# A change to a kernel

A Trainium2 kernel in raw Bass. Each change is traced through the code before it is run; then its result is given, and at the end why.

## The inputs

From the reference program:

~~~python
kernel_name = 'mk_seq_preln_d1_jaxref_r8_2855b1'
~~~

The reference program's inputs, by name, type and shape:

~~~text
L0_attn_x: float32 [1, 2048, 128]
L0_attn_Wq: float32 [128, 128]
L0_attn_Wk: float32 [128, 128]
L0_attn_Wv: float32 [128, 128]
L0_attn_Wo: float32 [128, 128]
L0_ffn_wqkv: float32 [2, 128, 1536]
L0_ffn_q_scale: float32 [2, 64]
L0_ffn_k_scale: float32 [2, 64]
L0_ffn_wo: float32 [2, 512, 128]
L0_ffn_ln_g: float32 [2, 128]
L0_ffn_ln_b: float32 [2, 128]
L0_ffn_w1: float32 [2, 128, 682]
L0_ffn_b1: float32 [2, 682]
L0_ffn_w2: float32 [2, 341, 128]
L0_ffn_b2: float32 [2, 128]
~~~

## The kernel

This version passes the check below. Parts that the changes do not touch are left out, as marked.

~~~python
from contextlib import ExitStack
import numpy as np
import concourse.bass as bass
from concourse import mybir
F32 = mybir.dt.float32
BF16 = mybir.dt.bfloat16
ALU = mybir.AluOpType
ACT = mybir.ActivationFunctionType
X_AXIS = mybir.AxisListType.X
P = 128
S = 2048
D = 128
T = S // P
BLK = 512
NB = S // BLK
TPB = BLK // P
H = 16
DH = D // H
PAIRS = H // 2
GROUPS = H // 4
HALF = 64
SPLIT = 6 * DH
# ... lines 23 to 28 left out
LH = 8
LD = 64
WIN = 64
INNER = LH * LD
HID = 341
HCH = (128, 128, 85)
LAYERS = 2
# ... lines 36 to 39 left out
def share(weights, steps):
# ... lines 41 to 44 left out
    ranges, n, at = [], 0, 0
# ... lines 46 to 52 left out
def build(nc, a, out):
    with ExitStack() as ctx:
        def sb(name, shape, dt=F32):
            return ctx.enter_context(nc.sbuf_tensor(name, shape, dt))
        keep = {
            "ps": ctx.enter_context(nc.psum_tensor("ps", [P, 8, BLK], F32)),
            "x": sb("x_rows", [P, T, D]),
            "ident": sb("ident", [P, P]),
            "identb": sb("identb", [P, P], BF16),
            "half": sb("minus_half", [P, 16]),
            "mv": sb("mean_var", [P, T, 2]),
            "rstd": sb("rstd", [P, T]),
            "stat": sb("stat", [P, T, 6]),
# ... lines 66 to 73 left out
def first_attention(nc, ctx, a, keep):
    def sb(name, shape, dt=F32):
        return ctx.enter_context(nc.sbuf_tensor(name, shape, dt))
    def sem(name):
        return ctx.enter_context(nc.semaphore(name))
    ps, x, ident, identb = keep["ps"], keep["x"], keep["ident"], keep["identb"]
    half, mv, rstd, stat = keep["half"], keep["mv"], keep["rstd"], keep["stat"]
# ... lines 81 to 93 left out
    part = sb("split_part", [P, 2, 2, 3, BLK], BF16)
# ... lines 95 to 100 left out
    s_x, s_w, s_rope, s_const = sem("x_loaded"), sem("weights_loaded"), sem("rope_loaded"), sem("const_loaded")
# ... lines 102 to 106 left out
    s_proj, s_v, s_vc = sem("projected"), sem("v_projected"), sem("v_copied")
# ... lines 108 to 114 left out
        both = range(2 * h, 2 * h + 2)
# ... lines 116 to 132 left out
    with nc.Block() as block:
        @block.sync
        def _(sp):
# ... lines 136 to 143 left out
            for par in range(2):
                at = HALF * par + SPLIT
# ... lines 146 to 151 left out
        def _(pool):
# ... lines 153 to 170 left out
        def _(dve):
# ... lines 172 to 208 left out
        def _(act):
            def copy_turned(b):
                act.wait_ge(s_xt, TPB * (b + 1))
                act.activation(xT[:, b * BLK:(b + 1) * BLK], ps[:, b % 2, :], ACT.Copy).then_inc(s_xtc, 1)
# ... lines 213 to 232 left out
        def _(pe):
            pe.wait_ge(s_const, 16 * 5)
            pe.wait_ge(s_w, 48)
            def turn(b):
                if b >= 2:
                    pe.wait_ge(s_xtc, b - 1)
                for j in range(TPB):
                    t = TPB * b + j
                    pe.wait_ge(s_xn, t + 1)
                    pe.transpose(ps[:, b % 2, j * P:(j + 1) * P], xn[:, t, :], ident[:, :]).then_inc(s_xt, 1)
# ... lines 243 to 262 left out
    OB, SM, RING = 4, 5, 3
    scale = float(DH) ** -0.5
# ... lines 265 to 267 left out
    s_st, s_e, s_av, s_oc = sem("scores"), sem("exps"), sem("values"), sem("out_copied")
# ... lines 269 to 293 left out
    with nc.Block() as block:
        @block.tensor
        def _(pe):
            def max_scores(k, n_unit):
# ... lines 298 to 302 left out
                last = c == t // TPB
                dst = ps[:, SM + n % RING, :]
# ... lines 305 to 309 left out
            def scores(k, kt, pr):
# ... lines 311 to 317 left out
                for par in range(2):
                    dst = ps[:, 2 * (n % 2) + par, 0:BLK - off]
# ... lines 320 to 364 left out
        def _(act):
            for k, (q, g) in enumerate(CHUNKS):
                for kt in range(n_steps(k)):
                    off = max(0, kt - TPB * q) * P
                    for pr in range(2):
                        n = 2 * (step_at[k] + kt) + pr
                        act.wait_ge(s_st, n + 1)
                        if n >= 4:
                            act.wait_ge(s_av, n // 2 - 1)
                        act.activation(probs[:, n // 2 % 2, pr, :, 0:BLK - off],
                                       ps[:, 2 * (n % 2):2 * (n % 2) + 2, 0:BLK - off], ACT.Exp,
                                       scale=scale).then_inc(s_e, 1)
        @block.vector
        def _(dve):
            def take_max(k, n):
# ... lines 380 to 382 left out
                at = 2 * par + pair % 2
# ... lines 384 to 395 left out
            def split_max(k):
                n = turn_slot[k]
                dve.wait_ge(s_sm, n + 1)
                turned = ps[0:4, SM + n % RING, :]
# ... lines 400 to 414 left out
        def _(sp):
            send_to_stacks(sp, 1)
            for k, (q, g) in enumerate(CHUNKS):
                sp.wait_ge(s_smr, turn_slot[k] + 1)
                for w in range(2):
                    for par in range(2):
                        at = HALF * par + SPLIT + w
                        sp.dma_start(qs[at:at + 1, q // 2, 2 * g:2 * g + 2, q % 2, :],
                                     mrow[2 * par:2 * par + 2, w, :]).then_inc(s_mrow[k % 2], 16)
            for k in (NC - 2, NC - 1):
                sp.wait_ge(s_mrow[k % 2], 64 * (k // 2 + 1))
def layers(nc, ctx, a, keep, out):
    def sb(name, shape, dt=F32):
        return ctx.enter_context(nc.sbuf_tensor(name, shape, dt))
    def sem(name):
        return ctx.enter_context(nc.semaphore(name))
    w = {
        "xs": sb("xs", [P, T, D]),
        "xa": sb("xa", [P, T, D]),
        "hT": sb("h_t", [P, WIN + S]),
        "wqkv": sb("wqkv", [P, LAYERS, 3 * INNER]),
        "wo": sb("wo_l", [P, LAYERS, INNER // P, D]),
        "w1": sb("w1", [P, LAYERS, 2 * HID]),
        "w2": sb("w2", [P, LAYERS, len(HCH), D]),
        "gb": sb("ln_gb", [P, LAYERS, 2]),
        "b1": sb("b1", [P, LAYERS, 2, len(HCH)]),
        "b2": sb("b2", [P, LAYERS, D]),
        "tab": sb("xpos_tab", [P, 2, T, 2, LD]),
        "qks": sb("qk_scale", [P, LAYERS, 2, LD]),
        "kT": sb("k_t", [P, INNER // P, WIN + S]),
# ... lines 445 to 447 left out
        "shift": sb("shift", [P, 2, P]),
        "work": keep["early"][:, :, :].rearrange("p n s -> p (n s)")[:, 0:7 * 1024],
    }
    outT, wo, pick, ps, ident = (keep[n] for n in ("early", "wo", "pick", "ps", "ident"))
# ... lines 452 to 454 left out
    xs, tab, qks = w["xs"], w["tab"], w["qks"]
    x, mv, rstd, stat, half = keep["x"], keep["mv"], keep["rstd"], keep["stat"], keep["half"]
# ... lines 457 to 459 left out
    s_pick, s_rd, s_on, s_ont, s_ontc, s_y, s_yadd = (sem(n) for n in (
        "picked", "rden_done", "o_normed", "o_turned", "o_turned_copied", "o_projected", "o_added"))
    with nc.Block() as block:
        @block.tensor
        def _(pe):
# ... lines 465 to 471 left out
            def turn(t):
                pe.wait_ge(s_on, t + 1)
                if t >= 2:
                    pe.wait_ge(s_ontc, t - 1)
                pe.transpose(ps[:, 2 + t % 2, 0:P], on[:, t % 2, :], ident[:, :]).then_inc(s_ont, 1)
# ... lines 477 to 490 left out
        def _(act):
            for t in range(T):
                act.wait_ge(s_ont, t + 1)
                if t >= 2:
                    act.wait_ge(s_y, t - 1)
                act.activation(onT[:, t % 2, :], ps[:, 2 + t % 2, 0:P],
                               ACT.Copy).then_inc(s_ontc, 1)
        @block.sync
        def _(sp):
# ... lines 500 to 513 left out
            for layer in range(LAYERS):
                sp.dma_start(w["wo"][:, layer, :, :], a["lwo"][layer].rearrange("(c p) n -> p c n", p=P)).then_inc(s_lw, 16)
                for c, rows in enumerate(HCH):
                    at = c * P
                    sp.dma_start(w["w2"][0:rows, layer, c, :], a["w2"][layer, at:at + rows, :]).then_inc(s_lw, 16)
            sp.wait_ge(s_lw, 16 * (7 + LAYERS * (1 + len(HCH))))
        @block.gpsimd
        def _(pool):
            pool.memset(w["hT"][:, 0:WIN + 1], 0.0).then_inc(s_zero, 1)
            pool.memset(w["kT"][:, :, 0:WIN], 0.0).then_inc(s_zero, 1)
# ... lines 524 to 527 left out
            pool.memset(w["v"][:, :, :, LD:LD + 1], 1.0).then_inc(s_zero, 1)
            pool.wait_ge(s_tab, 16 * 4)
            for b in range(NB):
                if b % 2 == 0:
                    scale_table(pool, w, 0, b // 2).then_inc(s_scaled, 1)
                tiles = slice(TPB * b, TPB * (b + 1))
                pool.wait_ge(s_stat, TPB * (b + 1))
                pool.tensor_scalar(rstd[:, tiles], mv[:, tiles, 1], 1e-5, None, ALU.add).then_inc(s_pool, 1)
                pool.wait_ge(s_pool, b + 1)
                pool.tensor_tensor(rstd[:, tiles], rstd[:, tiles], half[:, 0:TPB], ALU.pow).then_inc(s_rstd, 1)
# ... lines 538 to 540 left out
        def _(dve):
            def norm(t):
# ... lines 543 to 548 left out
                dve.tensor_tensor(on[:, t % 2, :].rearrange("p (h d) -> p h d", d=DH), got[:, :, 0:DH],
                                  rden[:, t % 2, :].unsqueeze(2).to_broadcast([P, H, DH]), ALU.mult).then_inc(s_on, 1)
            def add(t):
                dve.wait_ge(s_y, t + 1)
                dve.tensor_tensor(x[:, t, :], x[:, t, :], ps[:, 4 + t % 2, 0:D], ALU.add).then_inc(s_yadd, 1)
            def stats(t):
                dve.wait_ge(s_yadd, t + 1)
                dve.bn_stats(stat[:, t, :], x[:, t, :]).then_inc(s_dve, 1)
            def mean_var(t):
                dve.wait_ge(s_dve, t + 1)
                dve.bn_aggr(mv[:, t, :], stat[:, t, :]).then_inc(s_stat, 1)
            def layer_norm(t):
                dve.wait_ge(s_rstd, t // TPB + 1)
                dve.tensor_scalar(xs[:, t, :], x[:, t, :], mv[:, t, 0:1], rstd[:, t:t + 1],
                                  ALU.subtract, ALU.mult).then_inc(s_xs, 1)
            for i in range(T + 12):
                if i < T:
                    norm(i)
                for lag, step in ((3, add), (4, stats), (5, mean_var), (12, layer_norm)):
                    if 0 <= i - lag < T:
                        step(i - lag)
# ... lines 570 to 582 stand in the diff
        return ctx.enter_context(nc.sbuf_tensor(f"{name}_l{layer}", shape, F32))
    ps, ident, identb, half = keep["ps"], keep["ident"], keep["identb"], keep["half"]
    xs, xa, hT, kT, v, mask = w["xs"], w["xa"], w["hT"], w["kT"], w["v"], w["mask"]
    straight, exchanged = w["tab"][:, 0], w["tab"][:, 1]
    NH = 2 * LH
# ... lines 588 to 595 stand in the diff
    pb = sb("probs_b", [WIN, 2, HH, WIN])
    o = sb("out", [P, 2, INNER])
    oT = sb("out_t", [P, INNER])
    nmax = sb("nmax", [P, 2, HH])
    rden = sb("rden", [P, 2, HH])
    qpad = w["qpad"]
    QK, VB, SC, PA, PB, OB = 0, 2, 3, 5, 6, 7
    s_tx, s_h, s_qk, s_v, s_vc, s_sq, s_ss, s_clip, s_inv, s_hat, s_turned, s_plain, s_sum, s_t, s_tc = (
        sem(n) for n in ("x_turned", "h_ready", "qk_ready", "v_ready", "v_copied", "squares", "square_sums", "clipped",
                         "inverse_norms", "normalised", "exchanged_part", "straight_part", "rotated", "qk_turned",
                         "qk_copied"))
    s_s, s_nm, s_sub, s_e, s_pa, s_pb, s_pac, s_pbc, s_av, s_rd, s_o, s_ot, s_otc, s_y, s_xa = (
        sem(n) for n in ("w_scores", "w_max", "w_less_max", "w_exp", "w_turned_a", "w_turned_b", "w_copied_a",
# ... lines 609 to 619 stand in the diff
                sp.wait_ge(s_turned, 2 * T)
                for i in range(2):
                    sp.dma_start(w["tab"][:, i, :, :, :], a["xpos"][i]).then_inc(s_tab, 16)
        @block.tensor
# ... lines 624 to 668 stand in the diff
                    for j in range(2):
                        n = 2 * b + j
                        pe.matmul(bank[:, j, :], qpad[:, par, t % 2, n, :], kT[:, n, t * P:t * P + KEYS],
                                  start=j == 0, stop=False, skip_group_check=True)
                    m = mask[:, min(t, 1):min(t, 1) + 1, :].to_broadcast([P, 2, KEYS])
                    mm = pe.matmul(bank, identb[:, :], m, start=False, stop=True, skip_group_check=True)
                mm.then_inc(s_s, 1)
            def turn_probs(u):
                t, par = divmod(u, 2)
                pe.wait_ge(s_e, u + 1)
                if u >= 1:
                    pe.wait_ge(s_pac, u)
                if par == 0 and t >= 2:
                    pe.wait_ge(s_otc, t - 1)
                elif par == 0 and t == 1:
                    pe.wait_ge(s_pbc, u)
                elif par == 1 and t >= 2:
                    pe.wait_ge(s_xa, t - 1)
                elif par == 1:
# ... lines 688 to 695 left out
            def values(u):
                t, par = divmod(u, 2)
                pe.wait_ge(s_pac, u + 1)
                pe.wait_ge(s_pbc, u + 1)
                pe.wait_ge(s_vc, t + 2)
                if u >= 1:
                    pe.wait_ge(s_o, u)
                for n in range(HH):
                    cols = slice(n * (LD + 1), (n + 1) * (LD + 1))
                    pe.matmul(ps[:, OB, cols], pa[:, u % 2, n, :], v[:, t, 2 * n + par, :],
                              start=True, stop=False, skip_group_check=True)
                    mm = pe.matmul(ps[WIN:P, OB, cols], pb[:, u % 2, n, :], v[0:WIN, t + 1, 2 * n + par, :],
                                   start=False, stop=True, skip_group_check=True)
                mm.then_inc(s_av, 1)
            def turn_out(t):
                pe.wait_ge(s_o, 2 * t + 2)
                pe.wait_ge(s_pbc, min(2 * t + 4, U))
                if t >= 1:
                    pe.wait_ge(s_xa, t)
                for c in range(INNER // P):
                    mm = pe.transpose(ps[:, PB, c * P:(c + 1) * P], o[:, t % 2, c * P:(c + 1) * P], ident[:, :])
                mm.then_inc(s_ot, 1)
            def project_out(t):
                pe.wait_ge(s_otc, t + 1)
                pe.wait_ge(s_pbc, min(2 * t + 5, U))
                for c in range(INNER // P):
# ... lines 722 to 744 stand in the diff
                if 0 <= u - 1 < U:
                    turn_probs(u - 1)
                if i < T + 1:
# ... lines 748 to 755 stand in the diff
                act.wait_ge(s_tx, b + 1)
                at = WIN + b * BLK
                act.activation(hT[0:D // 2, at:at + BLK], ps[0:D // 2, VB, :], ACT.Copy).then_inc(s_h, 1)
                n = BLK if b < NB - 1 else BLK - 1
                act.activation(hT[D // 2:D, at + 1:at + 1 + n], ps[D // 2:D, VB, 0:n], ACT.Copy).then_inc(s_h, 1)
            def square(t):
# ... lines 762 to 783 stand in the diff
                act.activation(sub[:, u % 2, :, :], sub[:, u % 2, :, :], ACT.Exp, scale=8.0).then_inc(s_e, 1)
            def copy_probs(u):
                if u >= 2:
                    act.wait_ge(s_av, u - 1)
                act.wait_ge(s_pb, u + 1)
                act.activation(pb[:, u % 2].rearrange("p h q -> p (h q)"), ps[0:WIN, PB, 0:HH * WIN],
                               ACT.Copy).then_inc(s_pbc, 1)
                act.wait_ge(s_pa, u + 1)
                act.activation(pa[:, u % 2].rearrange("p h q -> p (h q)"), ps[:, PA, :], ACT.Copy).then_inc(s_pac, 1)
            def copy_out(t):
                act.wait_ge(s_ot, t + 1)
# ... lines 795 to 813 stand in the diff
                if 0 <= u - 1 < U:
                    copy_probs(u - 1)
                if 0 <= u < U:
# ... lines 817 to 822 stand in the diff
                pool.wait_ge(s_ss, t + 1)
                pool.tensor_scalar(norm[:, t % 2, 0, :], norm[:, t % 2, 0, :], 1e-24, None, ALU.max).then_inc(s_clip, 1)
                pool.wait_ge(s_clip, t + 1)
                if t >= 2:
                    pool.wait_ge(s_hat, t - 1)
                pool.tensor_tensor(norm[:, t % 2, 1, :], norm[:, t % 2, 0, :], half[:, :], ALU.pow).then_inc(s_inv, 1)
            def plain_part(t):
                pool.wait_ge(s_hat, t + 1)
                if t >= 2:
                    pool.wait_ge(s_sum, t - 1)
                pool.tensor_tensor(heads(plain[:, t % 2, :]), heads(hat[:, t % 2, :]),
                                   straight[:, t].unsqueeze(2).to_broadcast([P, 2, LH, LD]), ALU.mult).then_inc(s_plain, 1)
            for t in range(T):
                inverse_norm(t)
                plain_part(t)
            if layer + 1 < LAYERS:
                pool.wait_ge(s_tab, 32)
# ... lines 840 to 845 stand in the diff
                dve.wait_ge(s_sq, t + 1)
                if t >= 2:
                    dve.wait_ge(s_inv, t - 1)
                dve.tensor_reduce(norm[:, t % 2, 0, :], sq.rearrange("p (h d) -> p h d", d=LD), X_AXIS,
                                  ALU.add).then_inc(s_ss, 1)
# ... lines 851 to 858 stand in the diff
                dve.wait_ge(s_hat, t + 1)
                for k in range(2):
                    a, b = k * LD // 2, (1 - k) * LD // 2
                    dve.tensor_tensor(heads(turned[:, t % 2, :])[:, :, :, b:b + LD // 2],
                                      heads(hat[:, t % 2, :])[:, :, :, a:a + LD // 2],
                                      exchanged[:, t, :, a:a + LD // 2].unsqueeze(2).to_broadcast([P, 2, LH, LD // 2]),
                                      ALU.mult).then_inc(s_turned, 1)
            def rotate(t):
                dve.wait_ge(s_turned, 2 * t + 2)
                dve.wait_ge(s_plain, t + 1)
                dve.tensor_tensor(hat[:, t % 2, :], turned[:, t % 2, :], plain[:, t % 2, :], ALU.add).then_inc(s_sum, 1)
            def less_max(u):
                dve.wait_ge(s_s, u + 1)
                got = ps[:, SC:SC + 2, 0:2 * KEYS].rearrange("p b (h k) -> p b h k", h=2)
                dve.tensor_reduce(nmax[:, u % 2, :].rearrange("p (b h) -> p b h", b=2), got, X_AXIS, ALU.max,
                                  negate=True).then_inc(s_nm, 1)
                dve.wait_ge(s_nm, u + 1)
                if u >= 2:
                    dve.wait_ge(s_pa, u - 1)
                dve.tensor_tensor(sub[:, u % 2].rearrange("p (b h) k -> p b h k", b=2), got,
                                  nmax[:, u % 2, :].rearrange("p (b h) -> p b h", b=2).unsqueeze(3)
                                  .to_broadcast([P, 2, 2, KEYS]), ALU.add).then_inc(s_sub, 1)
            def divide(u):
                t, par = divmod(u, 2)
                dve.wait_ge(s_av, u + 1)
                got = ps[:, OB, 0:HH * (LD + 1)].rearrange("p (h d) -> p h d", d=LD + 1)
                dve.reciprocal(rden[:, u % 2, :], got[:, :, LD]).then_inc(s_rd, 1)
                dve.wait_ge(s_rd, u + 1)
                if t >= 2:
                    dve.wait_ge(s_ot, t - 1)
                dve.tensor_tensor(o[:, t % 2, :].rearrange("p (h a d) -> p h a d", a=2, d=LD)[:, :, par, :],
                                  got[:, :, 0:LD], rden[:, u % 2, :].unsqueeze(2).to_broadcast([P, HH, LD]),
                                  ALU.mult).then_inc(s_o, 1)
# ... lines 892 to 996 stand in the diff
                dve.wait_ge(s_sh, b + 1)
                for j in range(TPB):
                    dve.bn_stats(stat[:, j, 1, :], ps[:, SH, j * D // 2:(j + 1) * D // 2]).then_inc(s_st, 1)
# ... lines 1000 to 1006 stand in the diff
                for j in range(TPB):
                    t = TPB * b + j
                    dve.tensor_scalar(hn[:, j, 0:D // 2], xa[:, t, 0:D // 2], mv[:, t, 0:1], rstd[:, t:t + 1],
                                      ALU.subtract, ALU.mult).then_inc(s_hn, 1)
                    dve.tensor_scalar(hn[:, j, D // 2:D], ps[:, SH, j * D // 2:(j + 1) * D // 2], mv[:, t, 0:1],
                                      rstd[:, t:t + 1], ALU.subtract, ALU.mult).then_inc(s_hn, 1)
            def product(b, c):
                n = C * b + c
# ... lines 1015 to 1095 stand in the diff
    c["ident"] = np.eye(P, dtype=f32)
    c["identb"] = np.eye(P, dtype=bf16)
    ahead = np.where(np.arange(P)[None, :] > np.arange(P)[:, None], NEG, 0.0)
    c["mask_q"] = ahead.astype(bf16)
    c["mask_k"] = np.ascontiguousarray(ahead.T).astype(bf16)
# ... lines 1101 to 1110 left out
    rows = np.arange(P) // PAIRS % DH
    c["rope"] = np.stack([np.cos(ang)[:, rows].T, (np.sin(ang) * sign)[:, rows].T]).astype(f32)
    inv = (1.0 / np.power(10000.0, np.arange(0, LD, 2, dtype=f32).astype(np.float64) / LD).astype(f32)).astype(f32)
# ... lines 1114 to 1118 left out
    both = [np.concatenate([m, m], axis=1) for m in (np.cos(ang), np.sin(ang), grow)]
    sign = np.where(np.arange(LD) < LD // 2, 1.0, -1.0)
    tabs = []
    for m in (both[0], both[1] * sign):
        qk = np.stack([m * both[2], m / both[2]], axis=1)
# ... lines 1124 to 1126 left out
    hidden = (j > i) | (j < i - WIN)
# ... lines 1128 to 1130 left out
def kernel(L0_attn_x, L0_attn_Wq, L0_attn_Wk, L0_attn_Wv, L0_attn_Wo, L0_ffn_wqkv, L0_ffn_q_scale, L0_ffn_k_scale,
# ... lines 1132 to 1136 left out
    turned = order // DH * DH + (order % DH + DH // 2) % DH
# ... lines 1138 to 1145 left out
    b1 = np.zeros((P, LAYERS, 2, len(HCH)), np.float32)
    for c, rows in enumerate(HCH):
# ... lines 1148 to 1159 left out
~~~

## The check

Each version is built for the chip and then run in the instruction-level simulator with its race detector on. The run must end, and the outputs must be finite and agree with the reference within bounds. A version can fail by a data race, a semaphore race, a deadlock, NaN or inf, wrong values, a read of memory that it has not written, or a refusal by the build. The simulator fills memory that was never written with NaN and refuses most reads of bytes that still belong to an earlier tile.

## Change 1, to the kernel above

~~~diff
--- before.py
+++ after.py
@@ -570,13 +570,11 @@
             dve.wait_ge(s_xs, T)
     for layer in range(LAYERS):
         with ExitStack() as part:
-            layer_attention(nc, part, a, keep, w, layer)
-        with ExitStack() as part:
-            feed_forward(nc, part, keep, w, layer, out)
+            run_layer(nc, part, a, keep, w, layer, out)
 def scale_table(pool, w, layer, i):
     t4 = w["tab"][:, i, :, :, :]
     return pool.tensor_tensor(t4, t4, w["qks"][:, layer, :, :].unsqueeze(1).to_broadcast([P, T, 2, LD]), ALU.mult)
-def layer_attention(nc, ctx, a, keep, w, layer):
+def run_layer(nc, ctx, a, keep, w, layer, out):
     def sem(name):
         return ctx.enter_context(nc.semaphore(f"{name}_{layer}"))
     def sb(name, shape):
@@ -588,8 +586,8 @@
     HH = LH // 2
     U = 2 * T
     LAG = 3
-    work = w["work"][:, :].rearrange("p (n f) -> p n f", n=7)
-    sq, hat, turned, plain = work[:, 0, :], work[:, 1:3, :], work[:, 3:5, :], work[:, 5:7, :]
+    rows7 = w["work"][:, :].rearrange("p (n f) -> p n f", n=7)
+    sq, hat, turned, plain = rows7[:, 0, :], rows7[:, 1:3, :], rows7[:, 3:5, :], rows7[:, 5:7, :]
     norm = sb("norms", [P, 2, 2, NH])
     sub = sb("less_max", [P, 2, HH, KEYS])
     pa = sb("probs_a", [P, 2, HH, P])
@@ -609,11 +607,36 @@
                          "w_copied_b", "w_values", "w_rden", "w_out", "w_out_turned", "w_out_copied", "w_projected",
                          "w_added"))
     s_tab, s_scaled = sem("w_tables_in"), sem("w_tables_scaled")
+    def qk_bank(t):
+        return SC if t == 1 else QK
     def heads(ap):
         return ap.rearrange("p (i h d) -> p i h d", i=2, d=LD)
-    ROUNDS = T + LAG + 3
+    shift, x, rstd, mv = w["shift"], keep["x"], keep["rstd"], keep["mv"]
+    stat = ctx.enter_context(nc.sbuf_tensor(f"stat_{layer}", [P, TPB, 2, 6], F32))
+    work = w["work"]
+    hn = work[:, 0:TPB * D].rearrange("p (t c) -> p t c", t=TPB)
+    hnT = work[:, 512:512 + 2 * BLK].rearrange("p (b s) -> p b s", b=2)
+    gate = work[:, 1536:1536 + 2 * BLK].rearrange("p (b s) -> p b s", b=2)
+    hid = work[:, 2560:2560 + 2 * 3 * BLK].rearrange("p (b c s) -> p b c s", b=2, c=3)
+    res = work[:, 5632:5632 + 2 * TPB * D].rearrange("p (b t c) -> p b t c", b=2, t=TPB)
+    SH, HB, HID_BANK, YB = 0, 1, 2, 6
+    last = layer == LAYERS - 1
+    C = len(HCH)
+    s_sh, s_st, s_mv, s_eps, s_rs, s_hn, s_ht, s_htc, s_ag, s_gate, s_hid, s_down, s_x = (
+        sem(n) for n in ("f_shifted", "f_stats", "f_mean_var", "f_eps", "f_rstd", "f_normed", "f_turned", "f_copied",
+                         "f_hidden", "f_gate", "f_product", "f_out", "f_added"))
+    s_store, s_res, s_bias = sem("stored"), sem("f_residual"), sem("f_bias_in")
+    ROUNDS = T + LAG + 2
     with nc.Block() as block:
-        if layer + 1 < LAYERS:
+        if last:
+            @block.sync
+            def _(sp):
+                for b in range(NB):
+                    sp.wait_ge(s_x, b + 1)
+                    sp.dma_start(out[b * BLK:(b + 1) * BLK, :].rearrange("(t p) c -> p t c", p=P),
+                                 x[:, TPB * b:TPB * (b + 1), :]).then_inc(s_store, 16)
+                sp.wait_ge(s_store, 16 * NB)
+        else:
             @block.sync
             def _(sp):
                 sp.wait_ge(s_plain, T)
@@ -624,45 +647,51 @@
         def _(pe):
             def turn_x(b):
                 if b >= 1:
-                    pe.wait_ge(s_vc, TPB * (b - 1) + 1)
+                    pe.wait_ge(s_vc, TPB * (b - 1) + 2)
                 for j in range(TPB):
                     mm = pe.transpose(ps[:, VB, j * P:(j + 1) * P], xs[:, TPB * b + j, :], ident[:, :])
                 mm.then_inc(s_tx, 1)
             def project(t):
                 pe.wait_ge(s_h, 2 * (t // TPB + 1))
                 if t >= 2:
-                    pe.wait_ge(s_tc, 3 * (t - 1))
-                elif t == 1:
-                    pe.wait_ge(s_hat, 1)
-                    pe.wait_ge(s_sq, 1)
+                    read = t if t >= 3 else 1
+                    pe.wait_ge(s_hat, read)
+                    pe.wait_ge(s_sq, read)
                 at = WIN + t * P
                 for i in range(2):
-                    mm = pe.matmul(ps[:, QK + i, :], hT[:, at:at + P],
+                    mm = pe.matmul(ps[:, qk_bank(t) + i, :], hT[:, at:at + P],
                                    w["wqkv"][:, layer, i * INNER:(i + 1) * INNER], start=True, stop=True)
                 mm.then_inc(s_qk, 1)
-            def turn(t):
-                pe.wait_ge(s_sum, t + 1)
-                pe.wait_ge(s_hat, min(t + 2, T))
-                pe.wait_ge(s_sq, min(t + 2, T))
-                if t == T - 1:
-                    pe.wait_ge(s_tc, 3 * t)
-                for n in range(2 * INNER // P):
-                    mm = pe.transpose(ps[:, QK + n // 4, n % 4 * P:(n % 4 + 1) * P],
-                                      hat[:, t % 2, n * P:(n + 1) * P], ident[:, :])
+            def turn(t, i):
+                if i == 0:
+                    pe.wait_ge(s_sum, t + 1)
+                    pe.wait_ge(s_vc, min(t + 2, T + 1))
+                    if t % TPB == 0 and t // TPB + 1 < NB:
+                        pe.wait_ge(s_h, 2 * (t // TPB + 2))
+                    if t == T - 1:
+                        pe.wait_ge(s_tc, 3 * t)
+                else:
+                    pe.wait_ge(s_tc, 3 * t + 2)
+                for n in range(INNER // P):
+                    mm = pe.transpose(ps[:, VB, n * P:(n + 1) * P],
+                                      hat[:, t % 2, i * INNER + n * P:i * INNER + (n + 1) * P], ident[:, :])
                 mm.then_inc(s_t, 1)
             def project_values(t):
                 rows = P if t < T else WIN
                 pe.wait_ge(s_h, 2 * min(t // TPB + 1, NB))
-                if t % TPB == 1 and t // TPB + 1 < NB:
-                    pe.wait_ge(s_h, 2 * (t // TPB + 2))
                 if t >= 1:
                     pe.wait_ge(s_vc, t)
+                if t >= 2:
+                    pe.wait_ge(s_tc, 3 * (t - 1))
                 pe.matmul(ps[0:rows, VB, :], hT[:, t * P:t * P + rows], w["wqkv"][:, layer, 2 * INNER:3 * INNER],
                           start=True, stop=True).then_inc(s_v, 1)
             def scores(u):
                 t, par = divmod(u, 2)
                 if u >= 1:
                     pe.wait_ge(s_sub, u)
+                else:
+                    pe.wait_ge(s_hat, 2)
+                    pe.wait_ge(s_sq, 2)
                 pe.wait_ge(s_tc, 3 * (t + 1))
                 for b in range(2):
                     bank = ps[:, SC + b, 0:2 * KEYS].rearrange("p (h k) -> p h k", h=2)
@@ -722,23 +751,76 @@
                     mm = pe.matmul(ps[:, PB, 0:D], oT[:, c * P:(c + 1) * P], w["wo"][:, layer, c, :],
                                    start=c == 0, stop=c == INNER // P - 1)
                 mm.then_inc(s_y, 1)
+            def shift_tokens(b):
+                pe.wait_ge(s_xa, TPB * (b + 1))
+                if b >= 1:
+                    pe.wait_ge(s_hn, 2 * TPB * b)
+                else:
+                    pe.wait_ge(s_hat, T)
+                    pe.wait_ge(s_sq, T)
+                for j in range(TPB):
+                    t = TPB * b + j
+                    dst = ps[:, SH, j * D // 2:(j + 1) * D // 2]
+                    mm = pe.matmul(dst, shift[:, 0, :], xa[:, t, D // 2:D], start=True, stop=t == 0)
+                    if t >= 1:
+                        mm = pe.matmul(dst, shift[:, 1, :], xa[:, t - 1, D // 2:D], start=False, stop=True)
+                mm.then_inc(s_sh, 1)
+            def turn_normed(b):
+                pe.wait_ge(s_hn, 2 * TPB * (b + 1))
+                if b >= 1:
+                    pe.wait_ge(s_htc, b)
+                for j in range(TPB):
+                    mm = pe.transpose(ps[:, HB, j * P:(j + 1) * P], hn[:, j, :], ident[:, :])
+                mm.then_inc(s_ht, 1)
+            def hidden(b, c):
+                n = C * b + c
+                rows = HCH[c]
+                pe.wait_ge(s_htc, b + 1)
+                if n == 0:
+                    pe.wait_ge(s_vc, T + 1)
+                    pe.wait_ge(s_tc, 3 * T)
+                    pe.wait_ge(s_sub, U)
+                elif n == 1:
+                    pe.wait_ge(s_pac, U)
+                if n >= 2:
+                    pe.wait_ge(s_hid, n - 1)
+                for i in range(2):
+                    at = i * HID + c * P
+                    mm = pe.matmul(ps[0:rows, HID_BANK + 2 * (n % 2) + i, :], w["w1"][:, layer, at:at + rows], hnT[:, b % 2, :],
+                                   start=True, stop=True)
+                mm.then_inc(s_ag, 1)
+            def project_down(b):
+                pe.wait_ge(s_hid, C * (b + 1))
+                if b >= 2:
+                    pe.wait_ge(s_x, b - 1)
+                else:
+                    pe.wait_ge(s_xa, T)
+                for j in range(TPB):
+                    for c, rows in enumerate(HCH):
+                        mm = pe.matmul(ps[:, YB + b % 2, j * D:(j + 1) * D], hid[0:rows, b % 2, c, j * P:(j + 1) * P],
+                                       w["w2"][0:rows, layer, c, :], start=c == 0, stop=c == C - 1)
+                mm.then_inc(s_down, 1)
             turn_x(0)
             for i in range(ROUNDS):
                 u = 2 * (i - LAG)
                 if 0 <= u < U:
                     scores(u)
-                if i % TPB == 1 and i // TPB + 1 < NB:
-                    turn_x(i // TPB + 1)
                 if 0 <= i - 2 < T:
-                    turn(i - 2)
+                    turn(i - 2, 0)
                 if 0 <= u - 1 < U:
                     turn_probs(u - 1)
                 if i < T:
                     project(i)
                 if 0 <= u - 2 < U:
                     values(u - 2)
+                if 0 <= i - 2 < T:
+                    turn(i - 2, 1)
+                if i == T + 3:
+                    turn_normed(0)
                 if 0 <= u - 4 < U:
                     turn_out(u // 2 - 2)
+                if i == T + 4:
+                    hidden(0, 0)
                 u += 1
                 if 0 <= u < U:
                     scores(u)
@@ -748,8 +830,25 @@
                     project_values(i)
                 if 0 <= u - 2 < U:
                     values(u - 2)
+                if i % TPB == 1 and i // TPB + 1 < NB:
+                    turn_x(i // TPB + 1)
                 if 0 <= u - 5 < U:
                     project_out(u // 2 - 2)
+                if i in (T + 2, T + 3):
+                    shift_tokens(i - T - 2)
+            for b in range(NB + 1):
+                if 0 < b < NB:
+                    hidden(b, 0)
+                if b >= 1:
+                    project_down(b - 1)
+                if b < NB:
+                    hidden(b, 1)
+                if b + 1 < NB:
+                    turn_normed(b + 1)
+                if b + 2 < NB:
+                    shift_tokens(b + 2)
+                if b < NB:
+                    hidden(b, 2)
         @block.scalar
         def _(act):
             def copy_h(b):
@@ -762,22 +861,24 @@
                 act.wait_ge(s_qk, t + 1)
                 if t >= 1:
                     act.wait_ge(s_ss, t)
-                act.activation(sq, ps[:, QK:QK + 2, :].rearrange("p a b -> p (a b)"), ACT.Square).then_inc(s_sq, 1)
+                act.activation(sq, ps[:, qk_bank(t):qk_bank(t) + 2, :].rearrange("p a b -> p (a b)"), ACT.Square).then_inc(s_sq, 1)
             def copy_values(t):
                 rows = P if t < T else WIN
                 act.wait_ge(s_v, t + 1)
                 act.activation(v[0:rows, t, :, 0:LD], ps[0:rows, VB, :].rearrange("p (h d) -> p h d", d=LD),
                                ACT.Copy).then_inc(s_vc, 1)
-            def copy_qk(t):
-                act.wait_ge(s_t, t + 1)
+            def copy_q(t):
+                act.wait_ge(s_t, 2 * t + 1)
                 if t >= 2:
                     act.wait_ge(s_s, 2 * (t - 1))
-                at = WIN + t * P
                 for par in range(2):
                     rows = slice(HALF * par, HALF * (par + 1))
                     act.activation(qpad[rows, par, t % 2, :, :],
-                                   ps[rows, QK, :].rearrange("p (n q) -> p n q", q=P), ACT.Copy).then_inc(s_tc, 1)
-                act.activation(kT[:, :, at:at + P], ps[:, QK + 1, :].rearrange("p (n q) -> p n q", q=P),
+                                   ps[rows, VB, :].rearrange("p (n q) -> p n q", q=P), ACT.Copy).then_inc(s_tc, 1)
+            def copy_k(t):
+                act.wait_ge(s_t, 2 * t + 2)
+                at = WIN + t * P
+                act.activation(kT[:, :, at:at + P], ps[:, VB, :].rearrange("p (n q) -> p n q", q=P),
                                ACT.Copy).then_inc(s_tc, 1)
             def exp(u):
                 act.wait_ge(s_sub, u + 1)
@@ -795,19 +896,41 @@
                 if t >= 1:
                     act.wait_ge(s_y, t)
                 act.activation(oT[:, :], ps[:, PB, :], ACT.Copy).then_inc(s_otc, 1)
+            def copy_normed(b):
+                act.wait_ge(s_ht, b + 1)
+                if b == 0:
+                    act.wait_ge(s_ss, T)
+                elif b == 1:
+                    act.wait_ge(s_t, 2 * T)
+                if b >= 2:
+                    act.wait_ge(s_ag, C * (b - 1))
+                act.activation(hnT[:, b % 2, :], ps[:, HB, :], ACT.Identity, bias=w["gb"][:, layer, 1:2],
+                               scale=w["gb"][:, layer, 0:1]).then_inc(s_htc, 1)
+            def gelu(b, c):
+                n = C * b + c
+                rows = HCH[c]
+                act.wait_ge(s_ag, n + 1)
+                if n == 0:
+                    act.wait_ge(s_t, 2 * T)
+                if n >= 2:
+                    act.wait_ge(s_hid, n - 1)
+                act.activation(gate[0:rows, n % 2, :], ps[0:rows, HID_BANK + 2 * (n % 2) + 1, :], ACT.Gelu,
+                               bias=w["b1"][0:rows, layer, 1, c:c + 1]).then_inc(s_gate, 1)
             copy_h(0)
             for i in range(ROUNDS):
                 u = 2 * (i - LAG)
-                if i % TPB == 1 and i // TPB + 1 < NB:
-                    copy_h(i // TPB + 1)
                 if 0 <= i - 2 < T:
-                    copy_qk(i - 2)
+                    copy_q(i - 2)
                 if 0 <= u - 1 < U:
                     copy_probs(u - 1)
                 if 0 <= u < U:
                     exp(u)
                 if i < T:
                     square(i)
+                if 0 <= i - 2 < T:
+                    copy_k(i - 2)
+                if i == T + 3:
+                    copy_normed(0)
                 if 0 <= u - 4 < U:
                     copy_out(u // 2 - 2)
                 u += 1
@@ -817,6 +940,14 @@
                     exp(u)
                 if i < T + 1:
                     copy_values(i)
+                if i % TPB == 1 and i // TPB + 1 < NB:
+                    copy_h(i // TPB + 1)
+            for b in range(NB):
+                gelu(b, 0)
+                gelu(b, 1)
+                if b + 1 < NB:
+                    copy_normed(b + 1)
+                gelu(b, 2)
         @block.gpsimd
         def _(pool):
             def inverse_norm(t):
@@ -840,6 +971,23 @@
                 for i in range(2):
                     scale_table(pool, w, layer + 1, i).then_inc(s_scaled, 1)
                 pool.wait_ge(s_scaled, 2)
+            for b in range(NB):
+                tiles = slice(TPB * b, TPB * (b + 1))
+                pool.wait_ge(s_mv, TPB * (b + 1))
+                pool.tensor_scalar(mv[:, tiles, 1], mv[:, tiles, 1], 1e-5, None, ALU.add).then_inc(s_eps, 1)
+                pool.wait_ge(s_eps, b + 1)
+                pool.tensor_tensor(rstd[:, tiles], mv[:, tiles, 1], half[:, 0:TPB], ALU.pow).then_inc(s_rs, 1)
+                if b >= 2:
+                    pool.wait_ge(s_x, b - 1)
+                else:
+                    pool.wait_ge(s_sum, T)
+                ins = pool.tensor_tensor(res[:, b % 2, :, :], xa[:, tiles, :],
+                                         w["b2"][:, layer, :].unsqueeze(1).to_broadcast([P, TPB, D]), ALU.add)
+                if last:
+                    ins.then_inc(s_bias, 1)
+                    pool.wait_ge(s_bias, b + 1)
+                    ins = pool.tensor_tensor(res[:, b % 2, :, :], res[:, b % 2, :, :], x[:, tiles, :], ALU.add)
+                ins.then_inc(s_res, 1)
         @block.vector
         def _(dve):
             def sums(t):
@@ -851,8 +999,8 @@
             def normalise(t):
                 dve.wait_ge(s_inv, t + 1)
                 if t >= 2:
-                    dve.wait_ge(s_t, t - 1)
-                qk = ps[:, QK:QK + 2, :].rearrange("p i (h d) -> p (i h) d", d=LD)
+                    dve.wait_ge(s_t, 2 * (t - 1))
+                qk = ps[:, qk_bank(t):qk_bank(t) + 2, :].rearrange("p i (h d) -> p (i h) d", d=LD)
                 dve.tensor_tensor(hat[:, t % 2, :].rearrange("p (h d) -> p h d", d=LD), qk,
                                   norm[:, t % 2, 1, :].unsqueeze(2).to_broadcast([P, NH, LD]), ALU.mult).then_inc(s_hat, 1)
             def exchange(t):
@@ -892,105 +1040,7 @@
             def add(t):
                 dve.wait_ge(s_y, t + 1)
                 dve.tensor_tensor(xa[:, t, :], xs[:, t, :], ps[:, PB, 0:D], ALU.add).then_inc(s_xa, 1)
-            for i in range(ROUNDS):
-                u = 2 * (i - LAG)
-                if 0 <= i - 1 < T:
-                    exchange(i - 1)
-                if 0 <= u < U:
-                    less_max(u)
-                if i < T:
-                    sums(i)
-                if 0 <= u - 2 < U:
-                    divide(u - 2)
-                u += 1
-                if 0 <= i - 1 < T:
-                    rotate(i - 1)
-                if 0 <= u < U:
-                    less_max(u)
-                if 0 <= u - 2 < U:
-                    divide(u - 2)
-                if i < T:
-                    normalise(i)
-                if 0 <= u - 5 < U:
-                    add(u // 2 - 2)
-def feed_forward(nc, ctx, keep, w, layer, out):
-    def sem(name):
-        return ctx.enter_context(nc.semaphore(f"{name}_{layer}"))
-    ps, ident, half, x, rstd, mv = (keep[n] for n in ("ps", "ident", "half", "x", "rstd", "mv"))
-    xs, xa, shift = w["xs"], w["xa"], w["shift"]
-    stat = ctx.enter_context(nc.sbuf_tensor(f"stat_{layer}", [P, TPB, 2, 6], F32))
-    work = w["work"]
-    hn = work[:, 0:TPB * D].rearrange("p (t c) -> p t c", t=TPB)
-    hnT = work[:, 512:512 + 2 * BLK].rearrange("p (b s) -> p b s", b=2)
-    gate = work[:, 1536:1536 + 2 * BLK].rearrange("p (b s) -> p b s", b=2)
-    hid = work[:, 2560:2560 + 2 * 3 * BLK].rearrange("p (b c s) -> p b c s", b=2, c=3)
-    res = work[:, 5632:5632 + 2 * TPB * D].rearrange("p (b t c) -> p b t c", b=2, t=TPB)
-    SH, HB, YB = 4, 5, 6
-    last = layer == LAYERS - 1
-    C = len(HCH)
-    s_sh, s_st, s_mv, s_eps, s_rs, s_hn, s_ht, s_htc, s_ag, s_gate, s_hid, s_y, s_x = (
-        sem(n) for n in ("f_shifted", "f_stats", "f_mean_var", "f_eps", "f_rstd", "f_normed", "f_turned", "f_copied",
-                         "f_hidden", "f_gate", "f_product", "f_out", "f_added"))
-    s_store, s_res, s_bias = sem("stored"), sem("f_residual"), sem("f_bias_in")
-    with nc.Block() as block:
-        @block.tensor
-        def _(pe):
-            def shift_tokens(b):
-                if b >= 1:
-                    pe.wait_ge(s_hn, 2 * TPB * b)
-                for j in range(TPB):
-                    t = TPB * b + j
-                    dst = ps[:, SH, j * D // 2:(j + 1) * D // 2]
-                    mm = pe.matmul(dst, shift[:, 0, :], xa[:, t, D // 2:D], start=True, stop=t == 0)
-                    if t >= 1:
-                        mm = pe.matmul(dst, shift[:, 1, :], xa[:, t - 1, D // 2:D], start=False, stop=True)
-                mm.then_inc(s_sh, 1)
-            def turn(b):
-                pe.wait_ge(s_hn, 2 * TPB * (b + 1))
-                if b >= 1:
-                    pe.wait_ge(s_htc, b)
-                for j in range(TPB):
-                    mm = pe.transpose(ps[:, HB, j * P:(j + 1) * P], hn[:, j, :], ident[:, :])
-                mm.then_inc(s_ht, 1)
-            def hidden(b, c):
-                n = C * b + c
-                rows = HCH[c]
-                pe.wait_ge(s_htc, b + 1)
-                if n >= 2:
-                    pe.wait_ge(s_hid, n - 1)
-                for i in range(2):
-                    at = i * HID + c * P
-                    mm = pe.matmul(ps[0:rows, 2 * (n % 2) + i, :], w["w1"][:, layer, at:at + rows], hnT[:, b % 2, :],
-                                   start=True, stop=True)
-                mm.then_inc(s_ag, 1)
-            def down(b):
-                pe.wait_ge(s_hid, C * (b + 1))
-                if b >= 2:
-                    pe.wait_ge(s_x, b - 1)
-                for j in range(TPB):
-                    for c, rows in enumerate(HCH):
-                        mm = pe.matmul(ps[:, YB + b % 2, j * D:(j + 1) * D], hid[0:rows, b % 2, c, j * P:(j + 1) * P],
-                                       w["w2"][0:rows, layer, c, :], start=c == 0, stop=c == C - 1)
-                mm.then_inc(s_y, 1)
-            shift_tokens(0)
-            turn(0)
-            shift_tokens(1)
-            for b in range(NB + 1):
-                if b < NB:
-                    hidden(b, 0)
-                if b >= 1:
-                    down(b - 1)
-                if b < NB:
-                    hidden(b, 1)
-                if b + 1 < NB:
-                    turn(b + 1)
-                if b + 2 < NB:
-                    shift_tokens(b + 2)
-                if b < NB:
-                    hidden(b, 2)
-        @block.vector
-        def _(dve):
-            def stats(b):
+            def shift_stats(b):
                 n = 2 * TPB * b
                 for j in range(TPB):
                     dve.bn_stats(stat[:, j, 0, :], xa[:, TPB * b + j, 0:D // 2]).then_inc(s_st, 1)
@@ -1000,7 +1050,7 @@
                 for j in range(TPB):
                     dve.wait_ge(s_st, n + TPB + j + 1)
                     dve.bn_aggr(mv[:, TPB * b + j, :], stat[:, j, :, :].rearrange("p a b -> p (a b)")).then_inc(s_mv, 1)
-            def normalise(b):
+            def normalise_shifted(b):
                 dve.wait_ge(s_rs, b + 1)
                 if b >= 1:
                     dve.wait_ge(s_ht, b)
@@ -1015,81 +1065,55 @@
                 rows = HCH[c]
                 dve.wait_ge(s_gate, n + 1)
                 if b >= 2:
-                    dve.wait_ge(s_y, b - 1)
-                dve.scalar_tensor_tensor(out=hid[0:rows, b % 2, c, :], in0=ps[0:rows, 2 * (n % 2), :],
+                    dve.wait_ge(s_down, b - 1)
+                dve.scalar_tensor_tensor(out=hid[0:rows, b % 2, c, :], in0=ps[0:rows, HID_BANK + 2 * (n % 2), :],
                                          scalar=w["b1"][0:rows, layer, 0, c:c + 1], in1=gate[0:rows, n % 2, :],
                                          op0=ALU.add, op1=ALU.mult).then_inc(s_hid, 1)
-            def add(b):
+            def add_down(b):
                 tiles = slice(TPB * b, TPB * (b + 1))
-                dve.wait_ge(s_y, b + 1)
+                dve.wait_ge(s_down, b + 1)
                 dve.wait_ge(s_res, b + 1)
                 dve.tensor_tensor((x if last else xs)[:, tiles, :], res[:, b % 2, :, :],
                                   ps[:, YB + b % 2, :].rearrange("p (t c) -> p t c", t=TPB), ALU.add).then_inc(s_x, 1)
-            stats(0)
-            normalise(0)
-            stats(1)
+            for i in range(ROUNDS):
+                u = 2 * (i - LAG)
+                if 0 <= i - 1 < T:
+                    exchange(i - 1)
+                if 0 <= u < U:
+                    less_max(u)
+                if i < T:
+                    sums(i)
+                if 0 <= u - 2 < U:
+                    divide(u - 2)
+                if i == T + 3:
+                    normalise_shifted(0)
+                u += 1
+                if 0 <= i - 1 < T:
+                    rotate(i - 1)
+                if 0 <= u < U:
+                    less_max(u)
+                if 0 <= u - 2 < U:
+                    divide(u - 2)
+                if i < T:
+                    normalise(i)
+                if 0 <= u - 5 < U:
+                    add(u // 2 - 2)
+                if i in (T + 2, T + 3):
+                    shift_stats(i - T - 2)
             for b in range(NB + 1):
                 if b < NB:
                     product(b, 0)
                 if b + 1 < NB:
-                    normalise(b + 1)
+                    normalise_shifted(b + 1)
                 if b >= 1:
-                    add(b - 1)
+                    add_down(b - 1)
                 if b < NB:
                     product(b, 1)
                 if b + 2 < NB:
-                    stats(b + 2)
+                    shift_stats(b + 2)
                 if b < NB:
                     product(b, 2)
             dve.wait_ge(s_x, NB)
-        @block.gpsimd
-        def _(pool):
-            for b in range(NB):
-                tiles = slice(TPB * b, TPB * (b + 1))
-                pool.wait_ge(s_mv, TPB * (b + 1))
-                pool.tensor_scalar(mv[:, tiles, 1], mv[:, tiles, 1], 1e-5, None, ALU.add).then_inc(s_eps, 1)
-                pool.wait_ge(s_eps, b + 1)
-                pool.tensor_tensor(rstd[:, tiles], mv[:, tiles, 1], half[:, 0:TPB], ALU.pow).then_inc(s_rs, 1)
-                if b >= 2:
-                    pool.wait_ge(s_x, b - 1)
-                ins = pool.tensor_tensor(res[:, b % 2, :, :], xa[:, tiles, :],
-                                         w["b2"][:, layer, :].unsqueeze(1).to_broadcast([P, TPB, D]), ALU.add)
-                if last:
-                    ins.then_inc(s_bias, 1)
-                    pool.wait_ge(s_bias, b + 1)
-                    ins = pool.tensor_tensor(res[:, b % 2, :, :], res[:, b % 2, :, :], x[:, tiles, :], ALU.add)
-                ins.then_inc(s_res, 1)
-        @block.scalar
-        def _(act):
-            def copy_turned(b):
-                act.wait_ge(s_ht, b + 1)
-                if b >= 2:
-                    act.wait_ge(s_ag, C * (b - 1))
-                act.activation(hnT[:, b % 2, :], ps[:, HB, :], ACT.Identity, bias=w["gb"][:, layer, 1:2],
-                               scale=w["gb"][:, layer, 0:1]).then_inc(s_htc, 1)
-            def gelu(b, c):
-                n = C * b + c
-                rows = HCH[c]
-                act.wait_ge(s_ag, n + 1)
-                if n >= 2:
-                    act.wait_ge(s_hid, n - 1)
-                act.activation(gate[0:rows, n % 2, :], ps[0:rows, 2 * (n % 2) + 1, :], ACT.Gelu,
-                               bias=w["b1"][0:rows, layer, 1, c:c + 1]).then_inc(s_gate, 1)
-            copy_turned(0)
-            for b in range(NB):
-                gelu(b, 0)
-                gelu(b, 1)
-                if b + 1 < NB:
-                    copy_turned(b + 1)
-                gelu(b, 2)
-        if last:
-            @block.sync
-            def _(sp):
-                for b in range(NB):
-                    sp.wait_ge(s_x, b + 1)
-                    sp.dma_start(out[b * BLK:(b + 1) * BLK, :].rearrange("(t p) c -> p t c", p=P),
-                                 x[:, TPB * b:TPB * (b + 1), :]).then_inc(s_store, 16)
-                sp.wait_ge(s_store, 16 * NB)
 def shape_constants():
     f32, bf16 = np.float32, mybir.dt.np(BF16)
     c = {}
~~~

### Trace

1. Hunks in order.
   - Driver: `layer_attention` and `feed_forward` become one `run_layer`, hence one `Block` per layer.
   - `work` is renamed `rows7` on the attention side. The feed-forward views (hn, hnT, gate, hid, res) now coexist with sq/hat/turned/plain. `stat_{layer}` is added (192 bytes per partition). Banks are SH=0, HB=1, HID_BANK=2..5, YB=6,7. ROUNDS drops from 22 to 21.
   - SP: the store loop, or the table reload.
   - PE: `qk_bank`, split `turn(t, i)` into VB, changed waits, `turn_x` moved, feed-forward functions added.
   - ACT: `copy_q`/`copy_k`, `copy_normed`, `gelu`. Pool: residual loop. DVE: `s_t` doubled, feed-forward steps renamed and interleaved.

2. ROUNDS = 16+3+2 = 21, i = 0..20. Is any step lost? At i=20, u=34: `turn_out(u // 2 - 2)` is turn_out(15) (u-4=30), and with u=35 `project_out` is 15 (u-5=30). values(31) falls at i=19. Nothing is lost.

3. Banks 0,1 and 3,4 for q/k. project(0) uses 0,1; project(1) uses 3,4 with no wait, both free at block start. project(2) has read=1, so square(0) and normalise(0) are done. project(3) waits `s_hat` and `s_sq` at 3, covering t=2; project(10) waits 10. scores(0) overwrites banks 3,4 after `pe.wait_ge(s_hat, 2)` and `pe.wait_ge(s_sq, 2)`. ACT's square and DVE's normalise never meet in a bank: normalise follows s_inv, which follows s_ss, then s_sq. Closed.

4. VB (bank 2) now has four writers.
   - Round 0: turn_x(0), copy_h(0) raises s_h to 2, project_values(0) waits s_h 2.
   - Round 1: project_values(1) waits vc 1; turn_x(1) waits `TPB * (b - 1) + 2` = 2.
   - Round 2: turn(0,0) waits vc 2 and s_h 4, so copy_h(1) has read. copy_q raises s_tc to 2; turn(0,1) waits 2; copy_k makes 3; project_values(2) waits 3.
   - Round 9: project_values(9), then turn_x(3) waits vc 10. Round 10: turn(8,0) waits vc 10 and s_h 8.
   - Round 16: turn(14,0) waits vc 16; project_values(16) waits tc 45. Round 17: turn(15,0) waits vc 17 and tc 45; turn(15,1) waits 47.
   
   Every write follows the preceding read. The removed `s_h` wait in `project_values` is matched by the moved turn_x and the wait in `turn`.

5. hat reuse: `s_t` now counts two per tile. normalise(t) waits 2(t-1), which is turn(t-2,1). copy_q waits 2t+1, copy_k 2t+2. copy_q also waits `s_s` 2(t-1), so qpad slot t%2 has been read by scores(2t-3). All agree.

6. Is there a cycle in a middle round, i=10? PE: scores(14) needs sub 14 and tc 24, both from round 9. turn(8,0) needs sum 9 (round 9), copy_values(9) and copy_h(3), at the end of ACT round 9. project(10) needs hat 10 (normalise(9), round 9). turn(8,1) needs copy_q(8), the first item of ACT round 10, whose input turn(8,0) is earlier on PE. project_values(10) needs copy_k(8), after square(10), which needs project(10) and sums(9). normalise(10), late on DVE, needs turn(8,1), whose wait is met by ACT alone. No cycle.

7. Hand-over rounds 18 to 20.
   - Round 18: shift_tokens(0) waits xa 4, hat 16, sq 16, so bank 0 is free; shift_stats(0) raises s_mv to 4. Pool reaches its new loop after plain_part(15) and, in layer 0, the table DMA, which waits only on s_plain and s_turned; s_rs then becomes 1.
   - Round 19: DVE divide(30) needs values(30), ahead of turn_normed(0) on PE. normalise_shifted(0) raises s_hn to 8, turn_normed(0) passes, copy_normed(0) follows copy_probs(31), then copy_out(14). values(31) needs copy_probs(31), earlier on ACT. shift_tokens(1) waits xa 8 and hn 8; shift_stats(1) follows.
   - Round 20: hidden(0,0) waits htc 1, vc 17, tc 48, sub 32, all from earlier items. project_out(15), add(15) follow.
   
   No deadlock.

8. Tail: PE does hidden(0,1), turn_normed(1), shift_tokens(2), hidden(0,2), then hidden(1,0), project_down(0). DVE does product(0,0), normalise_shifted(1), product(0,1), shift_stats(2), product(0,2). hidden(0,2) waits hid 1; shift_tokens(2) waits hn 16 from normalise_shifted(1), needing rs 2. Pool gets there after res(0), which waits s_sum 16 and, in the last layer, Pool's own s_bias. Consistent.

9. PSUM hand-over. hidden(0,0) writes banks 2,3: vc 17 and tc 48 clear VB, `pe.wait_ge(s_sub, U)` clears 3 and 4. hidden(0,1) writes 4,5: `pe.wait_ge(s_pac, U)` clears PA. project_down(0), (1) write 6,7: xa 16 means PB was read by add(15); project_out(15) came after turn_out(15), which waited s_o 32, so OB is read. HB (1) is covered by hat and sq at 16.

10. SBUF overlay, in floats: sq 0-1023, hat 1024-3071, turned 3072-5119, plain 5120-7167.
   - hn 0-511: DVE waits s_rs, behind Pool's s_ss 16. hnT slot 0 (512-1023): ACT waits `s_ss, T`.
   - hnT slot 1 (1024-1535, hat slot 0): `act.wait_ge(s_t, 2 * T)`. gate (1536-2559): the same wait at n=0.
   - hid (2560-5631) over hat slot 1, turned, plain slot 0: product waits s_gate, behind s_t 32, behind s_sum 16, so exchange, plain_part and rotate have finished.
   - res (5632-6655) over plain: Pool waits `s_sum, T` for b=0, and b=1 follows on Pool.

11. With the Block boundary gone, does DVE read its own xa safely? The Trainium skill's VectorE page says the drain does not make a same-engine read-after-write safe. shift_stats(0) reads xa 0-3 with no direct wait on s_xa. Before it, divide(29) waits av 30; PE issued values(29) after turn_probs(29), which waited s_xa 13. The order comes through PE. shift_stats(2) needs 12: gate 2 follows turn_out(15), which waited xa 15. shift_stats(3) needs 16: add_down(0) waits s_down 1, after project_down(0) waited xa 16. The path is indirect but complete.

12. stat reuse in shift_stats(1): normalise_shifted(0) waited s_rs, behind all bn_aggr of block 0. Layer 0's add_down writes xs after add(15) and every turn_x read; layer 1's writes x only after s_res, which follows Pool's read. Names and operands: `hidden`, `last`, `C`, `x` do not collide in the printed lines; Pool touches only SBUF. The 192-byte growth is small and the total cannot be formed.

13. Forecast: no fault was found. The riskiest access is DVE's unguarded xa read in shift_stats, closed by turn_probs' `pe.wait_ge(s_xa, t - 1)` and project_down's `pe.wait_ge(s_xa, T)`; next is VB sharing, closed by step 4. The version should pass.

Verdict before the run: it passes the check (chance of passing: 86 in 100).

### Result

The version passed the check.

## Why change 1 passed

A near version failed with a data race:

~~~text
PsumBankConflict: PSUM bank conflict (core 0): DVE READ(ps) and the earlier PE WRITE(ps) both use PSUM bank 6, partitions 0-31, and nothing orders them: the earlier instruction is PE instruction #3716 and engine DVE is only synchronized with PE instructions through #3704.
Prior Instruction I-8872 :  PE Matmult out=[dt.float32@ps_set+3456:[[4096, 128], [1, 128]]] in=[dt.float32@w2_set+256:[[768, 85], [1, 128]], dt.float32@early_set+3968:[[8192, 85], [1, 128]]] start_tensor_calc=False stop_tensor_calc=True tile_size=(128, 128) tile_position=(0, 0)  update:S[f_out_0]++1
[cut]
~~~

From that version to this one:

~~~diff
--- before.py
+++ after.py
@@ -623,5 +623,5 @@
     last = layer == LAYERS - 1
     C = len(HCH)
-    s_sh, s_st, s_mv, s_eps, s_rs, s_hn, s_ht, s_htc, s_ag, s_gate, s_hid, s_y, s_x = (
+    s_sh, s_st, s_mv, s_eps, s_rs, s_hn, s_ht, s_htc, s_ag, s_gate, s_hid, s_down, s_x = (
         sem(n) for n in ("f_shifted", "f_stats", "f_mean_var", "f_eps", "f_rstd", "f_normed", "f_turned", "f_copied",
                          "f_hidden", "f_gate", "f_product", "f_out", "f_added"))
@@ -800,5 +800,5 @@
                         mm = pe.matmul(ps[:, YB + b % 2, j * D:(j + 1) * D], hid[0:rows, b % 2, c, j * P:(j + 1) * P],
                                        w["w2"][0:rows, layer, c, :], start=c == 0, stop=c == C - 1)
-                mm.then_inc(s_y, 1)
+                mm.then_inc(s_down, 1)
             turn_x(0)
             for i in range(ROUNDS):
@@ -1066,5 +1066,5 @@
                 dve.wait_ge(s_gate, n + 1)
                 if b >= 2:
-                    dve.wait_ge(s_y, b - 1)
+                    dve.wait_ge(s_down, b - 1)
                 dve.scalar_tensor_tensor(out=hid[0:rows, b % 2, c, :], in0=ps[0:rows, HID_BANK + 2 * (n % 2), :],
                                          scalar=w["b1"][0:rows, layer, 0, c:c + 1], in1=gate[0:rows, n % 2, :],
@@ -1072,5 +1072,5 @@
             def add_down(b):
                 tiles = slice(TPB * b, TPB * (b + 1))
-                dve.wait_ge(s_y, b + 1)
+                dve.wait_ge(s_down, b + 1)
                 dve.wait_ge(s_res, b + 1)
                 dve.tensor_tensor((x if last else xs)[:, tiles, :], res[:, b % 2, :, :],
~~~

Both halves of the layer now share one scope, and both had a semaphore called `s_y`: attention's `w_projected` and the feed-forward's `f_out`. The nested functions look names up when they run, after all bindings, so a second `s_y` would have captured `project_out`, `copy_out` and `add` as well. This version binds the later one as `s_down`, and only `project_down`, `product` and `add_down` use it.

The near version shows what that prevents. Its 16 `project_out` calls would already have raised `f_out_0` to 16, so `dve.wait_ge(s_y, b + 1)` in `add_down(0)`, asking for 1, orders nothing. The printed PE matmul increments `f_out_0`. Its output offset 3456 is 6·512 + 384, its right operand comes from `w2`, and its `early` offset 3968 is 2560 + 2·512 + 384. That fits the last matmul of `project_down(0)`, c = 2, j = 3, in bank 6; `project_down(2)` has the same offsets, but `add_down(0)` is the first to read with the wait already met. The DVE reader is cut off; it is likely `add_down(0)`. `s_res` comes from Pool and does not cover this matmul.

With `s_down` the count starts at 0, so `dve.wait_ge(s_down, b + 1)` means what it says. The deciding rule, that a wait must not be met without the increment it stands for, is read from the code; the bank conflict comes from the message.

The trace in hindsight. Steps 4, 9 and 10 carry most of the verdict: VB's writers in turn, the bank hand-over, and the overlay of `work`. The last part of step 11, for shift_stats(3), argues from `s_down` reaching 1 only through `project_down(0)`, which holds only because of the new name; `product(1, 1)`, whose gate 5 follows `project_down(0)` on PE, gives the same order without it. Step 12 checks `hidden`, `last`, `C` and `x` for collisions but omits `s_y`, the one semaphore name both halves had, so the new name was used without being examined. The pass settles the doubt about DVE reading its own `xa` for the checker's race detector only; the chip was not run. The space total in step 12 was not formed; the pass shows the build accepted it.

To carry over. When two functions are merged into one scope, list every semaphore name both bound: a later binding captures nested functions defined for the earlier one, and a wait can then be met by the wrong increments.
